# A change to a kernel

A Trainium2 kernel in raw Bass. Each change is traced through the code before it is run; then its result is given, and at the end why.

## The inputs

From the reference program:

~~~python
kernel_name = 'mk_flamingo_gated_d1_seqx_r8_0d9f3b'
~~~

The reference program's inputs, by name, type and shape:

~~~text
x: float32 [16, 64, 256]
ctx_2048: float32 [16, 64, 256]
g_xattn: float32 [1]
g_ffn: float32 [1]
L0_xattn_wq: float32 [256, 2048]
L0_xattn_wk: float32 [256, 512]
L0_xattn_wv: float32 [256, 512]
L0_xattn_wo: float32 [2048, 256]
L0_xattn_wk_ctx: float32 [256, 512]
L0_xattn_wv_ctx: float32 [256, 512]
L0_xattn_q_norm_w: float32 [128]
L0_xattn_k_norm_w: float32 [128]
L0_ffn_gate_w: float32 [256, 768]
L0_ffn_up_w: float32 [256, 768]
L0_ffn_down_w: float32 [768, 256]
L0_ffn_gate_scale: float32 [768]
L0_ffn_up_scale: float32 [768]
L0_ffn_down_scale: float32 [256]
~~~

## The kernel

This version passes the check below. Parts that the changes do not touch are left out, as marked.

~~~python
import math
from contextlib import ExitStack
import numpy as np
import concourse.bass as bass
from concourse import mybir
BATCHES, LEN, HID = 16, 64, 256
HEADS, GROUPS, DIM = 16, 4, 128
FF = 768
P = 128
TILES = BATCHES // 2
STEPS = TILES * GROUPS
HPG = HEADS // GROUPS
GW = HPG * DIM
KC = HID // P
# ... lines 15 to 26 left out
KV_KINDS = ("k_ctx", "k_self", "v_ctx", "v_self")
# ... lines 28 to 32 left out
NATIVE_TILES = {"kv": (3, 3, 3, 3), "q": (3, 3, 3, 3), "o": (3, 3, 3, 3)}
# ... lines 34 to 38 left out
TOKENS_SPLIT_FROM = min(NATIVE_TILES["kv"][1::2] + NATIVE_TILES["q"])
TOKENS_RAW_UNTIL = max(NATIVE_TILES["kv"][1::2] + NATIVE_TILES["q"])
CTX_SPLIT_FROM = min(NATIVE_TILES["kv"][0::2])
FF_LATE = {4 * t + 6 + n: (t, piece) for t in range(TILES) for n, piece in enumerate((0, 1, 2, None))}
# ... lines 43 to 47 left out
def native_output(s):
    return native("o", s % GROUPS, s // GROUPS)
def outputs_split(s):
    return sum(not native_output(i) for i in range(s + 1))
def outputs_raw(s):
    return sum(native_output(i) for i in range(s + 1))
def build(nc, x, ctx_in, wq, wk, wv, wo, wk_ctx, wv_ctx,
# ... lines 55 to 58 left out
    with ExitStack() as stack:
# ... lines 60 to 82 left out
        with nc.sbuf_tensor("kv_raw", [P, 4, KC, GW], f32) as kv_raw, \
                nc.sbuf_tensor("q_raw", [P, GROUPS, KC, GW], f32) as q_raw, \
                nc.sbuf_tensor("o_raw", [P, GROUPS, HPG, HID], f32) as o_raw:
# ... lines 86 to 89 left out
        w_kv = (sb("kv_hi", [P, 4, KC, GW], f32r), kv_lo)
        w_q = (sb("q_hi", [P, GROUPS, KC, GW], f32r), q_lo)
        w_o = (sb("o_hi", [P, GROUPS, HPG, HID], f32r), o_lo)
        split = {"kv": w_kv, "q": w_q, "o": w_o}
        w_ff = sb("w_ff", [P, 2, KC, FF], f16)
# ... lines 95 to 99 left out
        xt = [sb(f"xt_{a}", [P, 2, 2 * KC, P], f32r) for a in ("hi", "lo")]
# ... lines 101 to 112 left out
        ot_raw = sb("ot_raw", [P, HPG, P])
        ot_hi = sb("ot_hi", [P, HPG, P], f32r)
        ot_lo = sb("ot_lo", [P, HPG, P], f32r)
# ... lines 116 to 123 left out
        k_ssq = sb("k_ssq", [P, HPG])
        k_var = sb("k_var", [P, HPG])
        k_inv = sb("k_inv", [P, HPG])
# ... lines 127 to 135 left out
        x2t = [sb(f"x2t_{a}", [P, 2, KC, P], f16) for a in ("hi", "lo")]
# ... lines 137 to 141 left out
        ps_t, ps_q, ps_s, ps_o, ps_f, ps_k, ps_y, ps_p = (
            bank(n) for n in ("ps_transposed", "ps_q", "ps_scores", "ps_attn", "ps_ff", "ps_kv", "ps_y", "ps_probs"))
# ... lines 144 to 159 left out
        xc_turned, xt_raw_ready, xt_hi_ready, xt_lo_ready = (
            sem(n) for n in ("xc_turned", "xt_raw_ready", "xt_hi_ready", "xt_lo_ready"))
        ctx_hi_ready, ctx_lo_ready = sem("ctx_hi_ready"), sem("ctx_lo_ready")
        kv_made = {kind: sem(f"{kind}_made") for kind in KV_KINDS}
# ... lines 164 to 169 left out
        x1_ready, x2_counted, x2_averaged, x2_var_ready, x2_inv_ready, x2_ready, x2_turned, x2_hi_ready, x2_lo_ready = (
            sem(n) for n in ("x1_ready", "x2_counted", "x2_averaged", "x2_var_ready", "x2_inv_ready", "x2_ready",
                             "x2_turned", "x2_hi_ready", "x2_lo_ready"))
# ... lines 173 to 175 left out
        q_made, q_squared, q_cos_ready, q_sin_ready, q_rot_ready, ssq_moved, q_scale_ready, q_turned, qt_ready = (
            sem(n) for n in ("q_made", "q_squared", "q_cos_ready", "q_sin_ready", "q_rot_ready", "ssq_moved",
# ... lines 178 to 181 left out
        attn_made, ot_raw_ready, ot_hi_ready, ot_lo_ready, y_made = (
            sem(n) for n in ("attn_made", "ot_raw_ready", "ot_hi_ready", "ot_lo_ready", "y_made"))
        def step(u, k):
            return u * (2 * GROUPS) + k
        def tile(u, m):
            return u * 2 + m
        def is_step(u, k):
            return not isinstance(u, int) or 0 <= step(u, k) < STEPS
        def is_tile(u, m):
            return not isinstance(u, int) or 0 <= tile(u, m) < TILES
        def run_steps(eng, one_step):
            for k in range(LAST_STEP):
                one_step(0, k)
        def at_step(u, k):
            return step(u, k) if isinstance(u, int) else None
# ... lines 197 to 202 stand in the diff
        def tanh_part(u, m, piece):
            if last_tile(u, m) and piece:
                return probs[:, 2 * piece - 2:2 * piece, :]
            return tanh_g[:, :, :]
        def fuse_part(u, m, piece):
            if last_tile(u, m) and piece:
# ... lines 209 to 212 left out
        def last_tile(u, m):
            return isinstance(u, int) and tile(u, m) == TILES - 1
# ... lines 215 to 217 left out
            return ap.rearrange("p h (f j) -> p h f j", f=2)[:, :, ::-1, :]
        def halves(ap):
            return ap.rearrange("p h (f j) -> p h f j", f=2)
        def over_heads(row):
            return row.unsqueeze(1).broadcast_to([P, HPG, DIM])
        def staged(n):
# ... lines 224 to 234 stand in the diff
        @block.sync
        def _(sp):
            x_rows = x.rearrange("(t p) n -> p t n", p=P)
            out_rows = out.rearrange("(t p) n -> p t n", p=P)
            ctx_cols = ctx_in.rearrange("p (t n) -> p t n", t=TILES)
            kv_parts = [wk_ctx, wk, wv_ctx, wv]
            ff_parts = {"gate": gate_w, "up": up_w, "down": down_w}
            def load_chunk(n):
                kind, i = CHUNKS[n]
                if kind == "kv":
                    sp.dma_start(raw_chunk(kind, i), kv_parts[i]).then_inc(chunk_in[n], 16)
                elif kind == "q":
                    sp.dma_start(raw_chunk(kind, i), wq[i]).then_inc(chunk_in[n], 16)
                elif kind == "o":
                    sp.dma_start(raw_chunk(kind, i), wo[i]).then_inc(chunk_in[n], 16)
                else:
                    sp.dma_start(staged(n), ff_parts[kind][i]).then_inc(chunk_in[n], 16)
            def load_context(t):
                if t >= 2:
                    if native("kv", 0, t - 2):
                        sp.wait_ge(kv_made["k_ctx"], t - 1)
# ... lines 256 to 262 stand in the diff
                sp.wait_ge(result_ready, t + 1)
                sp.dma_start(out_rows[:, t, :], x_sb[:, t, :]).then_inc(out_done, 16)
            sp.dma_start(x_sb[:, 0, :], x_rows[:, 0, :]).then_inc(x0_in, 16)
            sp.dma_start(const[:, C_ID:C_ID + P], constants[:, C_ID:C_ID + P]).then_inc(ident_in, 16)
            load_context(0)
            for n in range(2):
                load_chunk(n)
            sp.dma_start(rope[:, :, :].rearrange("p a n -> p (a n)"),
                         norm_rows.rearrange("(a n) -> a n", a=1).broadcast_to([P, 4 * DIM])).then_inc(rows_in, 16)
            sp.dma_start(const[:, 0:C_ID], constants[:, 0:C_ID]).then_inc(const_in, 16)
            load_chunk(2)
            sp.dma_start(small[:, :], columns).then_inc(small_in, 16)
            for n in range(3, 5):
                load_chunk(n)
            sp.dma_start(x_sb[:, 1, :], x_rows[:, 1, :]).then_inc(x1_in, 16)
            load_context(1)
            for n in range(5, len(CHUNKS)):
                if n == CHUNKS.index(("o", 0)):
                    sp.dma_start(x_sb[:, 2:TILES, :], x_rows[:, 2:TILES, :]).then_inc(x_in, 16)
                load_chunk(n)
            sp.dma_start(down_rows[:, :], down_scale.rearrange("(a n) -> a n", a=1).broadcast_to([P, HID]))\
              .then_inc(down_rows_in, 16)
            for t in range(2, TILES):
                load_context(t)
                if t >= 4:
                    store_tile(t - 4)
            for t in range(TILES - 4, TILES):
                store_tile(t)
# ... lines 291 to 303 stand in the diff
                    last = nc.tensor.matmul(dst, lhs(i), weights[:, i, :], start=(i == 0), stop=(i == KC - 1))
                return last
            def weights_ready(kind, i, t):
                if t == 0:
                    pe.wait_ge(chunk_in[CHUNKS.index((kind, i))], 16)
                if t == NATIVE_TILES[kind][i]:
                    pe.wait_ge(w_lo_ready, SPLIT_ORDER.index((kind, i)) + 1)
            def turn(dst, srcs):
                for i, src in enumerate(srcs):
# ... lines 313 to 345 stand in the diff
                    pe.wait_ge(kc_ready, tile(u, m + 1) + 1)
                    turn(ps_t, [kn[:, h, :] for h in range(GROUPS)]).then_inc(kc_turned, 1)
            def warm_up():
                pe.wait_ge(ones_set, 1)
                for i in range(WARM_MATMULS):
                    nc.tensor.matmul(ps_y[:, 0:WARM_COLS], ones_bf[:, 0:P], ones_bf[:, :], start=(i == 0),
                                     stop=(i == WARM_MATMULS - 1))
            def first_projections():
                pe.wait_ge(xn_ready, 1)
                pe.wait_ge(ident_in, 16)
                turn(ps_t, [xn[:, i * P:(i + 1) * P] for i in range(KC)]).then_inc(xc_turned, 1)
# ... lines 357 to 359 left out
                one_pass(ps_q[:, :], lambda i: xt_raw[:, 0, i, :], q_raw[:, 0]).then_inc(q_made, 1)
# ... lines 361 to 367 left out
            def spread_nan(u, k):
                if at_step(u, k) == NAN_AT:
                    pe.wait_ge(bad_ready, 1)
                    pe.wait_ge(ones_set, 1)
                    for i in range(WIDE):
                        last = nc.tensor.matmul(ps_f[:, 0:1], ones_bf[:, 0:P], ff_bad[:, i:i + 1], start=(i == 0),
                                                stop=(i == WIDE - 1))
                    last.then_inc(nan_spread, 1)
            def feed_forward(u, slot):
                if slot is None:
# ... lines 378 to 400 stand in the diff
                        pe.wait_ge(quant_done, WIDE + 2)
                    if not last_tile(u, ff_m):
                        pe.wait_ge(fuse_ready, tile(u, ff_m) * 3 + 3)
                        pe.wait_ge(fuse_lo_ready, tile(u, ff_m) * 3 + 3)
                    for c in range(FC):
                        if last_tile(u, ff_m):
                            if c % 2 == 0:
                                pe.wait_ge(fuse_ready, tile(u, ff_m) * 3 + c // 2 + 1)
                            last = nc.tensor.matmul(ff_bank(u, ff_m, piece)[:, 0:HID],
                                                    fuse_part(u, ff_m, c // 2)[:, c % 2, :],
                                                    w_down[:, c, :].bitcast(f32), start=(c == 0), stop=(c == FC - 1))
                            continue
                        for a, part in enumerate((fuse_hi, fuse_lo)):
                            last = nc.tensor.matmul(ff_bank(u, ff_m, piece)[:, 0:HID], part[:, c, :], w_down[:, c, :],
                                                    start=(c == 0 and a == 0), stop=(c == FC - 1 and a == 1))
                    last.then_inc(down_made, 1)
            def keys_values(u, k):
                m, j = divmod(k, GROUPS)
                par, nxt = m % 2, (m + 1) % 2
                if is_tile(u, m + 1):
                    kind = KV_KINDS[j]
# ... lines 422 to 433 stand in the diff
                        if j == 1:
                            pe.wait_ge(kc_ready, t1 + 1)
                        if j == 2:
                            pe.wait_ge(ks_squared, t1 + 1)
                        if j == 3:
                            pe.wait_ge(vc_ready, t1 + 1)
                    if is_native:
                        tokens = ctx_t if kind.endswith("ctx") else xt_raw
                        one_pass(kv_bank(u, m + 1, j)[:, :], lambda i: tokens[:, nxt, i, :], kv_raw[:, j])\
# ... lines 443 to 457 stand in the diff
                        pe.wait_ge(x2_lo_ready, tile(u, m - 1) + 1)
                    if j == 0:
                        pe.wait_ge(ks_stored, tile(u, m) + 1)
                    turn(ps_t, [q_rot[:, h, :] for h in range(HPG)]).then_inc(q_turned, 1)
                if is_step(u, k + 1):
                    g1 = (k + 1) % GROUPS
                    p1 = ((k + 1) // GROUPS) % 2
                    if is_step(u, k):
                        pe.wait_ge(q_sin_ready, step(u, k) + 1)
                    if at_step(u, k) == 0:
                        pe.wait_ge(q_squared, 1)
# ... lines 469 to 480 stand in the diff
                    pe.wait_ge(qt_ready, step(u, k) + 1)
                if j == 0 and is_tile(u, m + 1):
                    pe.wait_ge(xn_ready, tile(u, m + 1) + 1)
                    turn(ps_t, [xn[:, i * P:(i + 1) * P] for i in range(KC)]).then_inc(xc_turned, 1)
                if j == 2 and is_tile(u, m - 1):
                    pe.wait_ge(x2_ready, tile(u, m - 1) + 1)
                    turn(ps_t, [x2n[:, i * P:(i + 1) * P] for i in range(KC)]).then_inc(x2_turned, 1)
# ... lines 488 to 490 left out
                if is_step(u, k):
                    if j == 0:
                        pe.wait_ge(ks_stored, tile(u, m) + 1)
                    if isinstance(u, int) and step(u, k) == 0:
                        pe.wait_ge(tables_ready, 6)
                    scores = four(ps_s)
                    for r in range(2):
                        rows = slice(r * LEN, (r + 1) * LEN)
                        nc.tensor.matmul(scores[rows, :, rows], ident_bf[:, rows],
                                         mask[:, :].unsqueeze(1).broadcast_to([P, HPG, LEN]),
                                         start=True, stop=False, skip_group_check=True)
                    for h in range(HPG):
                        for r in range(2):
                            last = nc.tensor.matmul(scores[r * LEN:(r + 1) * LEN, h, :], qt[:, r, h, :],
# ... lines 505 to 515 stand in the diff
                turn_context_keys(u, k)
                keys_values(u, k)
                if j in (1, 2):
                    feed_forward(u, FF_LATE.get(k))
                if is_step(u, k - 1):
                    g0, p0 = (k - 1) % GROUPS, ((k - 1) // GROUPS) % 2
# ... lines 522 to 527 stand in the diff
                                                pt[:, :].rearrange("p (h r l) -> p r h l", h=HPG, r=2)[:, r],
# ... lines 529 to 535 stand in the diff
        @block.scalar
        def _(act):
            def split_weights(u, k):
                for kind, i in SPLIT_AT.get(at_step(u, k), ()):
                    nc.scalar.activation(split[kind][0][:, i].rearrange("p c n -> p (c n)"), raw_chunk(kind, i), ACT.Copy)\
                        .then_inc(w_hi_ready, 1)
            def convert_weights(i):
                kind, c = FF_CHUNKS[i]
                act.wait_ge(quant_ready, i + 1)
                nc.scalar.activation(w_ff[:, ("gate", "up").index(kind), c, :], staged(CHUNKS.index(FF_CHUNKS[i])),
                                     ACT.Copy).then_inc(quant_done, 1)
            def square_heads(src, dst):
                for h in range(HPG):
                    last = nc.scalar.activation(squares[:, h, :], src[:, h * DIM:(h + 1) * DIM], ACT.Square,
                                                accum_out=dst[:, h:h + 1])
                return last
            def fuse_high(u, slot):
                ff_m, piece = slot or (None, None)
                if piece is not None and not last_tile(u, ff_m):
# ... lines 555 to 557 left out
            def copy_values(u, k):
                m, j = divmod(k, GROUPS)
                par, nxt = m % 2, (m + 1) % 2
                if j == 3 and is_tile(u, m + 1):
                    act.wait_ge(kv_made["v_ctx"], tile(u, m + 1) + 1)
                    for c in range(2):
                        last = nc.scalar.activation(values[c * LEN:(c + 1) * LEN, nxt, 1 - c, :],
                                                    kv_bank(u, m + 1, 2)[c * LEN:(c + 1) * LEN, :], ACT.Copy)
                    last.then_inc(vc_ready, 1)
                if j == 0 and is_tile(u, m):
                    act.wait_ge(kv_made["v_self"], tile(u, m) + 1)
                    for r in range(2):
                        last = nc.scalar.activation(values[r * LEN:(r + 1) * LEN, par, r, :],
                                                    kv_bank(u, m, 3)[r * LEN:(r + 1) * LEN, :], ACT.Copy)
                    last.then_inc(vs_ready, 1)
            def square_queries(u, k):
                m, j = divmod(k, GROUPS)
                par, nxt = m % 2, (m + 1) % 2
                if is_step(u, k + 1):
                    act.wait_ge(q_made, step(u, k + 1) + 1)
                    if is_step(u, k):
                        act.wait_ge(ssq_moved, step(u, k) + 1)
# ... lines 580 to 583 left out
                    square_heads(ps_q, ssq).then_inc(q_squared, 1)
            def tanh_gate(u, slot):
                ff_m, piece = slot or (None, None)
                if piece is not None:
# ... lines 588 to 590 left out
                    for i in range(2):
                        c = 2 * piece + i
                        last = nc.scalar.activation(tanh_part(u, ff_m, piece)[:, i, :],
                                                    ff_bank(u, ff_m, piece)[:, i * P:(i + 1) * P], ACT.Tanh,
                                                    scale=tanh_scale[:, c:c + 1])
                    last.then_inc(tanh_ready, 1)
            def one_step(u, k):
                m, j = divmod(k, GROUPS)
                par, nxt = m % 2, (m + 1) % 2
                if is_step(u, k - 2):
                    act.wait_ge(attn_made, step(u, k - 2) + 1)
                    if native_output(step(u, k - 2)):
                        nc.scalar.activation(ot_raw[:, :, :].rearrange("p h (r l) -> p r h l", r=2),
                                             ps_o[:, :].rearrange("p (r h l) -> p r h l", r=2, h=HPG), ACT.Copy)\
                            .then_inc(ot_raw_ready, 1)
                    else:
                        nc.scalar.activation(ot_hi[:, :, :].rearrange("p h (r l) -> p r h l", r=2),
                                             ps_o[:, :].rearrange("p (r h l) -> p r h l", r=2, h=HPG), ACT.Copy)\
                            .then_inc(ot_hi_ready, 1)
                if is_step(u, k):
                    act.wait_ge(q_turned, step(u, k) + 1)
                    nc.scalar.activation(qt[:, :, :, :], ps_t[:, :].rearrange("p (h r l) -> p r h l", h=HPG, r=2),
                                         ACT.Copy).then_inc(qt_ready, 1)
                if j == 1 and is_tile(u, m + 1):
                    t1 = tile(u, m + 1)
                    act.wait_ge(kv_made["k_ctx"], t1 + 1)
                    if is_step(u, k):
                        act.wait_ge(q_squared, step(u, k) + 1)
                    if is_tile(u, m):
                        act.wait_ge(ks_var_ready, t1)
                    square_heads(kv_bank(u, m + 1, 0), k_ssq).then_inc(kc_squared, 1)
# ... lines 622 to 629 left out
                if j == 2 and is_tile(u, m + 1):
                    t1 = tile(u, m + 1)
                    act.wait_ge(ks_roped, t1 + 1)
                    act.wait_ge(kc_var_ready, t1 + 1)
                    act.wait_ge(q_squared if is_step(u, k + 1) else kc_squared,
                                step(u, k + 1) + 1 if is_step(u, k + 1) else t1 + 1)
                    square_heads(kv_bank(u, m + 1, 1), k_ssq).then_inc(ks_squared, 1)
                if j == 0 and is_tile(u, m + 1):
                    act.wait_ge(xc_turned, tile(u, m + 1) + 1)
                    if tile(u, m + 1) < TOKENS_RAW_UNTIL:
                        nc.scalar.activation(xt_raw[:, nxt, :, :].rearrange("p c n -> p (c n)"), ps_t[:, 0:HID], ACT.Copy)\
                            .then_inc(xt_raw_ready, 1)
                    if tile(u, m + 1) >= TOKENS_SPLIT_FROM:
                        nc.scalar.activation(xt[0][:, nxt, 0:KC, :].rearrange("p c n -> p (c n)"), ps_t[:, 0:HID], ACT.Copy)\
                            .then_inc(xt_hi_ready, 1)
                if j == 2 and is_tile(u, m - 1):
                    act.wait_ge(x2_turned, tile(u, m - 1) + 1)
                    nc.scalar.activation(x2t[0][:, (m - 1) % 2, :, :].rearrange("p c n -> p (c n)"), ps_t[:, 0:HID], ACT.Copy)\
                        .then_inc(x2_hi_ready, 1)
# ... lines 649 to 653 left out
                if is_step(u, k - 1):
                    act.wait_ge(probs_turned, step(u, k - 1) + 1)
# ... lines 656 to 669 left out
                if is_step(u, k):
                    act.wait_ge(bias_ready, step(u, k) + 1)
                    for i in range(4):
                        last = nc.scalar.activation(probs[:, i, :], ps_s[:, i * P:(i + 1) * P], ACT.Exp,
                                                    bias=exp_bias[:, i:i + 1], scale=q_scale[:, k % 2, i:i + 1],
                                                    accum_out=row_sum[:, i:i + 1])
                    last.then_inc(exp_ready, 1)
                if j == 3 and is_tile(u, m + 2) and m + 2 >= CTX_SPLIT_FROM:
                    act.wait_ge(ctx_in_sem[par], 16 * ((m + 2) // 2 + 1))
                    if is_tile(u, m):
                        act.wait_ge(kv_made["v_ctx"], tile(u, m) + 1)
                    nc.scalar.activation(xt[0][:, par, KC:2 * KC, :], ctx_t[:, par, :, :], ACT.Copy)\
                        .then_inc(ctx_hi_ready, 1)
            def first_keys():
                act.wait_ge(xc_turned, 1)
                nc.scalar.activation(xt_raw[:, 0, :, :].rearrange("p c n -> p (c n)"), ps_t[:, 0:HID], ACT.Copy)\
                    .then_inc(xt_raw_ready, 1)
                act.wait_ge(kv_made["k_ctx"], 1)
                square_heads(kv_bank(0, 0, 0), k_ssq).then_inc(kc_squared, 1)
                act.wait_ge(kv_made["k_self"], 1)
                act.wait_ge(kc_squared, 1)
                act.wait_ge(kc_var_ready, 1)
                square_heads(kv_bank(0, 0, 1), k_ssq).then_inc(ks_squared, 1)
# ... lines 693 to 705 left out
                square_heads(ps_q, ssq).then_inc(q_squared, 1)
# ... lines 707 to 709 left out
        def _(dve):
            def as_f32(ap):
                return ap.bitcast(f32)
            def split_weights(u, k):
                for kind, i in SPLIT_AT.get(at_step(u, k), ()):
                    dve.wait_ge(w_hi_ready, SPLIT_ORDER.index((kind, i)) + 1)
                    tiles = NATIVE_TILES[kind][i]
                    if kind == "kv":
                        dve.wait_ge(kv_made[KV_KINDS[i]], tiles)
                    elif kind == "q":
                        dve.wait_ge(q_made, (tiles - 1) * GROUPS + i + 1)
                    else:
                        dve.wait_ge(y_made, (tiles - 1) * GROUPS + i + 1)
# ... lines 723 to 777 left out
            def down_row_scale():
# ... lines 779 to 781 left out
                nc.vector.tensor_scalar(down_rows[:, :], down_rows[:, :], tanh_gates[:, 1:2], ps_f[:, 0:1],
                                        ALU.mult, ALU.add).then_inc(scales_ready, 1)
            def rotate_queries(u, k):
                m, j = divmod(k, GROUPS)
                par, nxt = m % 2, (m + 1) % 2
                if is_step(u, k + 1):
                    dve.wait_ge(q_squared, step(u, k + 1) + 1)
                    if is_step(u, k):
                        dve.wait_ge(q_turned, step(u, k) + 1)
                    nc.vector.tensor_tensor(q_rot[:, :, :], four(ps_q), over_heads(rope[:, 0, :]), ALU.mult)\
                        .then_inc(q_cos_ready, 1)
                    if is_step(u, k):
                        dve.wait_ge(q_rot_ready, step(u, k) + 1)
                    nc.vector.tensor_tensor(halves(q_sin[:, :, :]), rotated(four(ps_q)), halves(over_heads(rope[:, 1, :])),
                                            ALU.mult).then_inc(q_sin_ready, 1)
            def gate_and_fuse(u, slot):
                if slot is None:
                    return
                ff_m, piece = slot
                if piece is not None:
# ... lines 802 to 804 left out
                    nc.vector.scalar_tensor_tensor(gated.rearrange("p a n -> p (a n)"),
                                                   gated.rearrange("p a n -> p (a n)"), 1.0,
                                                   ff_bank(u, ff_m, piece)[:, 0:2 * P], ALU.add, ALU.mult).then_inc(gated_ready, 1)
                    dve.wait_ge(gated_ready, count)
                    if piece > 0 and not last_tile(u, ff_m):
                        dve.wait_ge(fuse_lo_ready, count - 1)
                    elif piece == 0 and is_tile(u, ff_m - 1):
                        dve.wait_ge(result_ready, tile(u, ff_m))
                    for i in range(2):
                        c = 2 * piece + i
                        last = nc.vector.scalar_tensor_tensor(fuse_part(u, ff_m, piece)[:, i, :], gated[:, i, :],
                                                              fuse_scale[:, c:c + 1],
                                                              ff_bank(u, ff_m, piece)[:, (2 + i) * P:(3 + i) * P],
                                                              ALU.mult, ALU.mult)
                    last.then_inc(fuse_ready, 1)
                if piece is None:
                    dve.wait_ge(down_made, tile(u, ff_m) + 1)
                    if not last_tile(u, ff_m):
                        dve.wait_ge(fuse_lo_ready, tile(u, ff_m) * 3 + 3)
                    nc.vector.tensor_tensor(down_y, ff_bank(u, ff_m, piece)[:, 0:HID], down_rows[:, :], ALU.mult)\
                        .then_inc(down_scaled, 1)
                    if last_tile(u, ff_m):
                        dve.wait_ge(down_scaled, tile(u, ff_m) + 1)
                        nc.vector.tensor_tensor(x_tile(u, ff_m), down_y, x_tile(u, ff_m), ALU.add)\
                            .then_inc(result_ready, 1)
            def attention_low(u, k):
                if is_step(u, k - 2) and not native_output(step(u, k - 2)):
                    dve.wait_ge(ot_hi_ready, outputs_split(step(u, k - 2)))
                    nc.vector.tensor_tensor(ot_lo[:, :, :].rearrange("p h (r l) -> p r h l", r=2),
                                            ps_o[:, :].rearrange("p (r h l) -> p r h l", r=2, h=HPG),
                                            as_f32(ot_hi[:, :, :]).rearrange("p h (r l) -> p r h l", r=2), ALU.subtract)\
                        .then_inc(ot_lo_ready, 1)
            def one_step(u, k):
                m, j = divmod(k, GROUPS)
                par, nxt = m % 2, (m + 1) % 2
                if at_step(u, k) not in SHORT_OF_VECTOR:
                    attention_low(u, k)
# ... lines 842 to 855 left out
                if j == 1 and is_tile(u, m + 1):
                    t1 = tile(u, m + 1)
                    dve.wait_ge(kc_squared, t1 + 1)
                    if is_tile(u, m):
                        dve.wait_ge(ks_inv_ready, t1)
                    nc.vector.tensor_scalar(k_var[:, :], k_ssq[:, :], 1.0 / DIM, RMS_EPS, ALU.mult, ALU.add)\
                        .then_inc(kc_var_ready, 1)
                gate_and_fuse(u, FF_LATE.get(k - 1))
                if j == 2 and is_tile(u, m + 1):
                    t1 = tile(u, m + 1)
                    dve.wait_ge(kv_made["k_self"], t1 + 1)
                    dve.wait_ge(kc_turned, t1 + 1)
                    nc.vector.tensor_tensor(k_cos[:, :, :], four(kv_bank(u, m + 1, 1)), over_heads(rope[:, 2, :]), ALU.mult)
                    nc.vector.tensor_tensor(halves(k_sin[:, :, :]), rotated(four(kv_bank(u, m + 1, 1))),
                                            halves(over_heads(rope[:, 3, :])), ALU.mult).then_inc(ks_roped, 1)
                if j == 1 and is_tile(u, m + 1):
# ... lines 872 to 874 left out
                    nc.vector.tensor_tensor(kn[:, :, :], four(kv_bank(u, m + 1, 0)),
                                            k_inv[:, :].unsqueeze(2).broadcast_to([P, HPG, DIM]), ALU.mult).then_inc(kc_ready, 1)
                rotate_queries(u, k)
                if j == 2 and is_tile(u, m - 1):
                    dve.wait_ge(x2_hi_ready, tile(u, m - 1) + 1)
                    nc.vector.tensor_tensor(x2t[1][:, (m - 1) % 2, :, :].rearrange("p c n -> p (c n)"), ps_t[:, 0:HID],
# ... lines 881 to 887 stand in the diff
                if j == 2 and is_tile(u, m + 1):
                    dve.wait_ge(ks_squared, tile(u, m + 1) + 1)
                    dve.wait_ge(kc_inv_ready, tile(u, m + 1) + 1)
                    nc.vector.tensor_scalar(k_var[:, :], k_ssq[:, :], 1.0 / DIM, RMS_EPS, ALU.mult, ALU.add)\
                        .then_inc(ks_var_ready, 1)
                if at_step(u, k) in SHORT_OF_VECTOR:
                    attention_low(u, k)
                if is_step(u, k):
                    dve.wait_ge(scores_made, step(u, k) + 1)
                    nc.vector.tensor_reduce(row_max[:, :], four(ps_s), AX.X, ALU.max).then_inc(max_ready, 1)
                    dve.wait_ge(max_ready, step(u, k) + 1)
                    dve.wait_ge(q_scale_ready, step(u, k) + 1)
# ... lines 900 to 907 left out
                if j == 1 and is_tile(u, m - 1):
                    count = tile(u, m - 1) + 1
                    dve.wait_ge(y_made, step(u, k - 2) + 1)
                    nc.vector.scalar_tensor_tensor(x_tile(u, m - 1), ps_y[:, 0:HID], tanh_gates[:, 0:1], x_tile(u, m - 1),
                                                   ALU.mult, ALU.add).then_inc(x1_ready, 1)
                    dve.wait_ge(x1_ready, count)
                    nc.vector.bn_stats(x2_stats[:, :], x_tile(u, m - 1)).then_inc(x2_counted, 1)
                    dve.wait_ge(x2_counted, count)
                if is_step(u, k + 1):
                    if is_step(u, k):
                        dve.wait_ge(q_scale_ready, step(u, k) + 1)
# ... lines 919 to 933 left out
                split_weights(u, k)
                if at_step(u, k) in ROUND_AT:
                    rounding_constant(ROUND_AT[step(u, k)])
                if is_step(u, k):
                    dve.wait_ge(exp_ready, step(u, k) + 1)
                    nc.vector.reciprocal(row_inv[:, :], row_sum[:, :]).then_inc(inv_ready, 1)
# ... lines 940 to 946 stand in the diff
                    round_weights(ROUND_AT[step(u, k)])
                if at_step(u, k) in ROUND_AT:
                    out_of_range(ROUND_AT[step(u, k)])
            def normalize(t):
                dve.wait_ge(x0_in if t == 0 else x1_in, 16)
                nc.vector.bn_stats(ln_stats[:, :], x_sb[:, t, :]).then_inc(ln_counted, 1)
# ... lines 953 to 963 left out
            def first_keys_and_queries():
                by_head = k_inv[:, :].unsqueeze(2).broadcast_to([P, HPG, DIM])
# ... lines 966 to 969 left out
                nc.vector.tensor_tensor(kn_first[:, :, :], four(kv_bank(0, 0, 0)), by_head, ALU.mult).then_inc(kc_ready, 1)
# ... lines 971 to 974 left out
                nc.vector.tensor_tensor(k_cos[:, :, :], four(kv_bank(0, 0, 1)), over_heads(rope[:, 2, :]), ALU.mult)
                nc.vector.tensor_tensor(halves(k_sin[:, :, :]), rotated(four(kv_bank(0, 0, 1))),
# ... lines 977 to 982 left out
                dve.wait_ge(q_made, 1)
                nc.vector.tensor_tensor(q_rot[:, :, :], four(ps_q), over_heads(rope[:, 0, :]), ALU.mult)\
                    .then_inc(q_cos_ready, 1)
                nc.vector.tensor_tensor(halves(q_sin[:, :, :]), rotated(four(ps_q)), halves(over_heads(rope[:, 1, :])),
# ... lines 987 to 998 left out
        def _(pool):
            def inverse_root(dst, src):
                return nc.gpsimd.tensor_tensor(dst, src, minus_half[:, 0:src.shape[1]], ALU.pow)
            def fuse_rest(u, slot):
                if slot is None:
                    return
                ff_m, piece = slot
                if piece is not None and not last_tile(u, ff_m):
# ... lines 1007 to 1011 left out
                if piece is None and not last_tile(u, ff_m):
# ... lines 1013 to 1021 left out
            def one_step(u, k):
                m, j = divmod(k, GROUPS)
                if j == 1 and is_tile(u, m + 1):
                    t1 = tile(u, m + 1)
                    pool.wait_ge(kc_var_ready, t1 + 1)
                    if is_tile(u, m):
                        pool.wait_ge(ks_ready, t1)
                    inverse_root(k_inv[:, :], k_var[:, :]).then_inc(kc_inv_ready, 1)
                fuse_rest(u, FF_LATE.get(k - 1))
                if j == 2 and is_tile(u, m + 1):
                    t1 = tile(u, m + 1)
                    pool.wait_ge(ks_roped, t1 + 1)
                    nc.gpsimd.tensor_tensor(k_cos[:, :, :], k_cos[:, :, :], k_sin[:, :, :], ALU.add)\
                        .then_inc(ks_added, 1)
                if is_step(u, k + 1):
                    pool.wait_ge(q_sin_ready, step(u, k + 1) + 1)
# ... lines 1038 to 1041 left out
                if j == 2 and is_tile(u, m + 1):
                    t1 = tile(u, m + 1)
                    pool.wait_ge(ks_var_ready, t1 + 1)
                    pool.wait_ge(kc_ready, t1 + 1)
                    inverse_root(k_inv[:, :], k_var[:, :]).then_inc(ks_inv_ready, 1)
                    pool.wait_ge(ks_added, t1 + 1)
                    pool.wait_ge(ks_inv_ready, t1 + 1)
# ... lines 1049 to 1051 left out
                if is_step(u, k + 1):
                    pool.wait_ge(ssq_moved, step(u, k + 1) + 1)
                    if is_step(u, k - 1):
                        pool.wait_ge(exp_ready, step(u, k - 1) + 1)
# ... lines 1056 to 1066 left out
                if is_step(u, k):
                    pool.wait_ge(inv_ready, step(u, k) + 1)
# ... lines 1069 to 1143 left out
~~~

## The check

Each version is built for the chip and then run in the instruction-level simulator with its race detector on. The run must end, and the outputs must be finite and agree with the reference within bounds. A version can fail by a data race, a semaphore race, a deadlock, NaN or inf, wrong values, a read of memory that it has not written, or a refusal by the build. The simulator fills memory that was never written with NaN and refuses most reads of bytes that still belong to an earlier tile. The race detector takes semaphore waits and drains, with what follows from them, as order. Queue order serves between TensorE's matmuls and transposes, except in the row-tile case below; on another engine it does not order a compute instruction's write after an earlier compute instruction's read, whatever the distance. It also counts as data races, when nothing orders them, two engines on one PSUM bank and 32-partition quadrant, reads included; two matmuls from different row tiles of one tiling mode into one bank and quadrant; and two Pool instructions in which different Q7 cores both read or both write the same 16 partitions, the cores being counted from each operand's start partition. A wait on an engine's compute instruction covers its earlier compute instructions. Most reads of SBUF or PSUM bytes last written under another tensor's name are refused, padding included.

## Change 1, to the kernel above

~~~diff
--- before.py
+++ after.py
@@ -197,6 +197,8 @@
         def kv_bank(u, m, j):
             return (ps_k, ps_f, ps_o, ps_p)[j] if first_tile(u, m) else ps_k
         def ff_bank(u, m, piece):
+            if tile(u, m) == TILES - 2 and piece == 2:
+                return ps_q
             return {0: ps_f, 1: ps_k, 2: ps_s, None: ps_q}[piece] if last_tile(u, m) else ps_f
         def projects_late(u, k):
             return isinstance(u, int) and (step(u, k) < 2 * GROUPS or step(u, k) >= STEPS - GROUPS)
@@ -224,11 +226,10 @@
             return stage[:, FF_CHUNKS.index(CHUNKS[n]), :]
         def raw_chunk(kind, i):
             return raw[kind][:, i].rearrange("p c n -> p (c n)")
-        def tokens_ready(eng, t, is_native):
-            if is_native:
-                eng.wait_ge(xt_raw_ready, t + 1)
-            else:
-                eng.wait_ge(xt_lo_ready, t - TOKENS_SPLIT_FROM + 1)
+        def tokens_split(t):
+            return t - TOKENS_SPLIT_FROM + 1
+        def context_split(t):
+            return t - CTX_SPLIT_FROM + 1
         def x_tile(u, m):
             return x_sb[:, tile(u, m), :]
         block = stack.enter_context(nc.Block())
@@ -256,7 +257,7 @@
                     if native("kv", 2, t - 2):
                         sp.wait_ge(kv_made["v_ctx"], t - 1)
                     if t - 2 >= CTX_SPLIT_FROM:
-                        sp.wait_ge(ctx_lo_ready, t - 2 - CTX_SPLIT_FROM + 1)
+                        sp.wait_ge(ctx_lo_ready, context_split(t - 2))
                 sp.dma_start(ctx_t[:, t % 2, :, :].rearrange("p c n -> p (c n)"), ctx_cols[:, t, :])\
                   .then_inc(ctx_in_sem[t % 2], 16)
             def store_tile(t):
@@ -291,13 +292,13 @@
             sp.wait_ge(out_done, 16 * TILES)
         @block.tensor
         def _(pe):
-            def three_passes(dst, lhs, rhs, terms):
-                n, passes = 0, [(0, 0), (0, 1), (1, 0)]
-                for i in range(terms):
-                    for a, b in passes:
-                        last = nc.tensor.matmul(dst, lhs(a, i), rhs(b, i), start=(n == 0),
-                                                stop=(n == 3 * terms - 1))
-                        n += 1
+            def high_passes(dst, lhs, rhs):
+                for i in range(KC):
+                    for b in range(2):
+                        nc.tensor.matmul(dst, lhs(0, i), rhs(b, i), start=(i == 0 and b == 0), stop=False)
+            def low_passes(dst, lhs, rhs):
+                for i in range(KC):
+                    last = nc.tensor.matmul(dst, lhs(1, i), rhs(0, i), start=False, stop=(i == KC - 1))
                 return last
             def one_pass(dst, lhs, weights):
                 for i in range(KC):
@@ -313,33 +314,35 @@
                     last = nc.tensor.matmul(dst[:, i * P:(i + 1) * P], src, ident, start=True, stop=True,
                                             is_transpose=True)
                 return last
-            def output_projection(u, k):
-                m, j = divmod(k, GROUPS)
+            def output_high(u, k):
                 if is_step(u, k - 2):
-                    g0 = (k - 2) % GROUPS
-                    m0 = (k - 2) // GROUPS
-                    s0 = step(u, k - 2)
+                    s0, g0, m0 = k - 2, (k - 2) % GROUPS, (k - 2) // GROUPS
                     weights_ready("o", g0, m0)
+                    if g0 == 0 and is_tile(u, m0 - 1):
+                        pe.wait_ge(x1_ready, tile(u, m0))
                     if native_output(s0):
                         pe.wait_ge(ot_raw_ready, outputs_raw(s0))
+                        for h in range(HPG):
+                            last = nc.tensor.matmul(ps_y[:, 0:HID], ot_raw[:, h, :], o_raw[:, g0, h, :],
+                                                    start=(g0 == 0 and h == 0), stop=(g0 == GROUPS - 1 and h == HPG - 1))
+                        last.then_inc(y_made, 1)
                     else:
-                        pe.wait_ge(ot_lo_ready, outputs_split(s0))
-                    if g0 == 0 and is_tile(u, m0 - 1):
-                        pe.wait_ge(x1_ready, tile(u, m0))
-                    ot = (ot_hi, ot_lo)
-                    n = 0
+                        pe.wait_ge(ot_hi_ready, outputs_split(s0))
+                        for h in range(HPG):
+                            for b in range(2):
+                                nc.tensor.matmul(ps_y[:, 0:HID], ot_hi[:, h, :], w_o[b][:, g0, h, :],
+                                                 start=(g0 == 0 and h == 0 and b == 0), stop=False)
+            def output_low(u, k):
+                if is_step(u, k - 2) and not native_output(k - 2):
+                    s0, g0 = k - 2, (k - 2) % GROUPS
+                    pe.wait_ge(ot_lo_ready, outputs_split(s0))
                     for h in range(HPG):
-                        if native_output(s0):
-                            last = nc.tensor.matmul(ps_y[:, 0:HID], ot_raw[:, h, :], o_raw[:, g0, h, :],
-                                                    start=(g0 == 0 and h == 0),
-                                                    stop=(g0 == GROUPS - 1 and h == HPG - 1))
-                            continue
-                        for a, b in ((0, 0), (0, 1), (1, 0)):
-                            last = nc.tensor.matmul(ps_y[:, 0:HID], ot[a][:, h, :], w_o[b][:, g0, h, :],
-                                                    start=(g0 == 0 and n == 0),
-                                                    stop=(g0 == GROUPS - 1 and n == 3 * HPG - 1))
-                            n += 1
+                        last = nc.tensor.matmul(ps_y[:, 0:HID], ot_lo[:, h, :], w_o[0][:, g0, h, :], start=False,
+                                                stop=(g0 == GROUPS - 1 and h == HPG - 1))
                     last.then_inc(y_made, 1)
+            def output_projection(u, k):
+                output_high(u, k)
+                output_low(u, k)
             def turn_context_keys(u, k):
                 m, j = divmod(k, GROUPS)
                 if j == 1 and is_tile(u, m + 1):
@@ -378,23 +381,25 @@
                     return
                 ff_m, piece = slot
                 if piece is not None:
-                    pe.wait_ge(x2_lo_ready, tile(u, ff_m) + 1)
+                    pe.wait_ge(x2_hi_ready, tile(u, ff_m) + 1)
                     if tile(u, ff_m) == 0 and piece == 0:
                         pe.wait_ge(quant_done, WIDE)
                         pe.wait_ge(scales_ready, 3)
                     if piece == 0 and is_tile(u, ff_m - 1):
                         pe.wait_ge(down_scaled, tile(u, ff_m))
-                    elif piece > 0 and not last_tile(u, ff_m):
+                    elif piece > 0 and ff_bank(u, ff_m, piece) is ps_f:
                         pe.wait_ge(fuse_ready, tile(u, ff_m) * 3 + piece)
                     bank_f = ff_bank(u, ff_m, piece)
-                    for i, (w, c) in enumerate(((0, 2 * piece), (0, 2 * piece + 1), (1, 2 * piece), (1, 2 * piece + 1))):
-                        n = 0
-                        for kc in range(KC):
-                            for a in range(2):
-                                last = nc.tensor.matmul(bank_f[:, i * P:(i + 1) * P],
-                                                        w_ff[:, w, kc, c * P:(c + 1) * P], x2t[a][:, ff_m % 2, kc, :],
-                                                        start=(n == 0), stop=(n == 2 * KC - 1))
-                                n += 1
+                    blocks = ((0, 2 * piece), (0, 2 * piece + 1), (1, 2 * piece), (1, 2 * piece + 1))
+                    for a in range(2):
+                        if a == 1:
+                            pe.wait_ge(x2_lo_ready, tile(u, ff_m) + 1)
+                        for i, (w, c) in enumerate(blocks):
+                            for kc in range(KC):
+                                last = nc.tensor.matmul(bank_f[:, i * P:(i + 1) * P], w_ff[:, w, kc, c * P:(c + 1) * P],
+                                                        x2t[a][:, ff_m % 2, kc, :],
+                                                        start=(a == 0 and i == 0 and kc == 0),
+                                                        stop=(a == 1 and kc == KC - 1), skip_group_check=True)
                     last.then_inc(ff_made, 1)
                 if piece is None:
                     if tile(u, ff_m) == 0:
@@ -422,12 +427,14 @@
                     t1 = tile(u, m + 1)
                     is_native = native("kv", j, t1)
                     weights_ready("kv", j, t1)
-                    if kind.endswith("self"):
-                        tokens_ready(pe, t1, is_native)
+                    if is_native and kind.endswith("self"):
+                        pe.wait_ge(xt_raw_ready, t1 + 1)
                     elif is_native:
                         pe.wait_ge(ctx_in_sem[nxt], 16 * (t1 // 2 + 1))
+                    elif kind.endswith("self"):
+                        pe.wait_ge(xt_hi_ready, tokens_split(t1))
                     else:
-                        pe.wait_ge(ctx_lo_ready, t1 - CTX_SPLIT_FROM + 1)
+                        pe.wait_ge(ctx_hi_ready, context_split(t1))
                     if t1 > 0:
                         if j == 0:
                             pe.wait_ge(vs_ready, t1)
@@ -443,15 +450,23 @@
                             .then_inc(kv_made[kind], 1)
                         return
                     base = KC if kind.endswith("ctx") else 0
-                    three_passes(kv_bank(u, m + 1, j)[:, :], lambda a, i: xt[a][:, nxt, base + i, :],
-                                 lambda b, i: w_kv[b][:, j, i, :], KC).then_inc(kv_made[kind], 1)
+                    tokens, weights = (lambda a, i: xt[a][:, nxt, base + i, :]), (lambda b, i: w_kv[b][:, j, i, :])
+                    high_passes(kv_bank(u, m + 1, j)[:, :], tokens, weights)
+                    if kind.endswith("self"):
+                        pe.wait_ge(xt_lo_ready, tokens_split(t1))
+                    else:
+                        pe.wait_ge(ctx_lo_ready, context_split(t1))
+                    low_passes(kv_bank(u, m + 1, j)[:, :], tokens, weights).then_inc(kv_made[kind], 1)
             def one_step(u, k):
                 m, j = divmod(k, GROUPS)
                 par, nxt = m % 2, (m + 1) % 2
                 if is_step(u, k):
                     pe.wait_ge(q_rot_ready, step(u, k) + 1)
                     if j == 1 and is_tile(u, m + 1):
-                        tokens_ready(pe, tile(u, m + 1), tile(u, m + 1) < TOKENS_SPLIT_FROM)
+                        if tile(u, m + 1) >= TOKENS_SPLIT_FROM:
+                            pe.wait_ge(xt_lo_ready, tokens_split(tile(u, m + 1)))
+                        else:
+                            pe.wait_ge(xt_raw_ready, tile(u, m + 1) + 1)
                     if j == 2 and is_tile(u, m + 1):
                         pe.wait_ge(kc_stored, tile(u, m + 1) + 1)
                     if j == 3 and is_tile(u, m - 1):
@@ -469,12 +484,15 @@
                     q_tile = tile(u, (k + 1) // GROUPS)
                     is_native = native("q", g1, q_tile)
                     weights_ready("q", g1, q_tile)
-                    tokens_ready(pe, q_tile, is_native)
                     if is_native:
+                        pe.wait_ge(xt_raw_ready, q_tile + 1)
                         one_pass(ps_q[:, :], lambda i: xt_raw[:, p1, i, :], q_raw[:, g1]).then_inc(q_made, 1)
                     else:
-                        three_passes(ps_q[:, :], lambda a, i: xt[a][:, p1, i, :], lambda b, i: w_q[b][:, g1, i, :], KC)\
-                            .then_inc(q_made, 1)
+                        tokens, weights = (lambda a, i: xt[a][:, p1, i, :]), (lambda b, i: w_q[b][:, g1, i, :])
+                        pe.wait_ge(xt_hi_ready, tokens_split(q_tile))
+                        high_passes(ps_q[:, :], tokens, weights)
+                        pe.wait_ge(xt_lo_ready, tokens_split(q_tile))
+                        low_passes(ps_q[:, :], tokens, weights).then_inc(q_made, 1)
                 if not projects_late(u, k):
                     output_projection(u, k)
                 if is_step(u, k):
@@ -505,11 +523,15 @@
                                                     kt[:, par, j, 2 * r:2 * r + 2, :],
                                                     start=False, stop=(h == HPG - 1), skip_group_check=True)
                     last.then_inc(scores_made, 1)
+                if at_step(u, k) == STEPS:
+                    feed_forward(u, FF_LATE.get(k))
                 if is_step(u, k - 1):
                     pe.wait_ge(probs_ready, step(u, k - 1) + 1)
                     turn(ps_p, [probs[:, i, :] for i in range(4)]).then_inc(probs_turned, 1)
                 if projects_late(u, k):
-                    output_projection(u, k)
+                    output_high(u, k)
+                    if at_step(u, k) != STEPS:
+                        output_low(u, k)
                 spread_nan(u, k)
                 if j in (0, 3) and at_step(u, k) != STEPS:
                     feed_forward(u, FF_LATE.get(k))
@@ -522,6 +544,8 @@
                     pe.wait_ge(pt_ready, step(u, k - 1) + 1)
                     if g0 == 0:
                         pe.wait_ge(vs_ready, tile(u, (k - 1) // GROUPS) + 1)
+                    if at_step(u, k) == STEPS:
+                        pe.wait_ge(ot_lo_ready, outputs_split(k - 2))
                     for r in range(2):
                         last = nc.tensor.matmul(ps_o[:, r * 256:(r + 1) * 256],
                                                 values[:, p0, r, g0 * DIM:(g0 + 1) * DIM],
@@ -529,7 +553,7 @@
                                                 start=True, stop=True)
                     last.then_inc(attn_made, 1)
                 if at_step(u, k) == STEPS:
-                    feed_forward(u, FF_LATE.get(k))
+                    output_low(u, k)
             warm_up()
             first_projections()
             run_steps(pe, one_step)
@@ -881,7 +905,7 @@
                                             x2t[0][:, (m - 1) % 2, :, :].rearrange("p c n -> p (c n)"),
                                             ALU.subtract).then_inc(x2_lo_ready, 1)
                 if j == 0 and is_tile(u, m + 1) and tile(u, m + 1) >= TOKENS_SPLIT_FROM:
-                    dve.wait_ge(xt_hi_ready, tile(u, m + 1) - TOKENS_SPLIT_FROM + 1)
+                    dve.wait_ge(xt_hi_ready, tokens_split(tile(u, m + 1)))
                     nc.vector.tensor_tensor(xt[1][:, nxt, 0:KC, :].rearrange("p c n -> p (c n)"), ps_t[:, 0:HID],
                                             as_f32(xt[0][:, nxt, 0:KC, :].rearrange("p c n -> p (c n)")), ALU.subtract)\
                         .then_inc(xt_lo_ready, 1)
@@ -940,7 +964,7 @@
                 if at_step(u, k) == NAN_AT + 1:
                     down_row_scale()
                 if j == 3 and is_tile(u, m + 2) and m + 2 >= CTX_SPLIT_FROM:
-                    dve.wait_ge(ctx_hi_ready, m + 2 - CTX_SPLIT_FROM + 1)
+                    dve.wait_ge(ctx_hi_ready, context_split(m + 2))
                     nc.vector.tensor_tensor(xt[1][:, par, KC:2 * KC, :], ctx_t[:, par, :, :],
                                             as_f32(xt[0][:, par, KC:2 * KC, :]), ALU.subtract).then_inc(ctx_lo_ready, 1)
                 if at_step(u, k) in ROUND_AT:
~~~

### Trace

1. The hunks, in order.
- `ff_bank`: tile 6 (TILES-2), piece 2 goes to `ps_q`.
- `tokens_ready` is removed; `tokens_split` and `context_split` only compute indices. The sync hunk is a renaming.
- `three_passes` becomes `high_passes` and `low_passes` (`xt`, `w_kv`, `w_q`; banks `ps_k`, `ps_q`).
- `output_projection` is divided into `output_high` and `output_low` (`ot_hi`, `ot_lo`, `ps_y`, `y_made`).
- `feed_forward`: pass `a` becomes outermost, there is one start per bank, the `x2_hi_ready` wait comes first and `x2_lo_ready` second; the `fuse_ready` wait now depends on the bank.
- `keys_values` and the query projection: hi wait, high passes, lo wait, low passes.
- Step 32 on TensorE: `feed_forward` moves ahead of the probability transposes, a wait on `ot_lo_ready` is added before the attention matmuls, and `output_low` moves after them.
- Two VectorE waits are renamed.

2. Index helpers. `TOKENS_SPLIT_FROM` = 3 and `CTX_SPLIT_FROM` = 3. `tokens_split(3)` = 1 and `tokens_split(7)` = 5, the same numbers as the removed formulas. `load_context(5)` waits for `context_split(3)` = 1, as before. Nothing changes there.

3. High and low passes. With KC = 2, `high_passes` issues (hi,hi) and (hi,lo) for i = 0 and 1, with start only on the first. `low_passes` adds (lo,hi) twice, with stop on the last. Nothing else enters that bank between the two calls, so the same six products are summed. First split tile, t1 = 3, k = 8: `pe.wait_ge(ctx_hi_ready, 1)`; ScalarE raises it at k = 7, where m + 2 = 3. `ctx_lo_ready` is raised by VectorE at the end of k = 7. At k = 9, `k_self` waits for `xt_hi_ready` 1, raised at k = 8. Both lo waits stand before the reads of `xt[1]`.

4. Can `xt` be overwritten too early? ScalarE waits for `kv_made["v_ctx"]` before the context half is rewritten, and that increment now sits on the last low matmul, after all reads. The token half is rewritten after `xc_turned`, issued by TensorE after the older projections; the Trainium skill's TensorE page says that matmuls start and complete in program order. Step j == 1 still waits for `xt_lo_ready` before `ps_t` is reused. This closes.

5. `ps_q` at the query projection: `pe.wait_ge(q_sin_ready, step(u, k) + 1)` still precedes, and VectorE waited for `q_squared` before reading. The bank is free before the first high pass.

6. `feed_forward` accumulation. The first matmul (a = 0, i = 0, kc = 0) has start. By the Trainium skill's PSUM page a `first_mm` matmul clears the bits of the whole 2 KiB bank on its quadrants; here all 128 partitions are written. Blocks 1 to 3 start with clear bits and overwrite, kc = 1 adds, and all of a = 1 adds. No second start clears a partial sum, so the values hold. `x2t[0]` is covered by `x2_hi_ready`, `x2t[1]` by the `x2_lo_ready` wait at a == 1.

7. Tile 6 in the new bank. `FF_LATE` gives tile 6 pieces 0, 1, 2, None at k = 30, 31, 32, 33, and tile 7 at 34 to 37. At k = 32 TensorE writes `ps_q`. Its previous content is step 31's query, made at k = 30; TensorE waited for `q_rot_ready` 32 at k = 31, which follows `q_sin_ready` and thus `q_squared`. Both readers are finished. The next writer of `ps_q` is tile 7's down projection at k = 37, after `fuse_ready` 22 or more, past tile 6's reads by VectorE.

8. Does the dropped `fuse_ready` wait for piece 2 expose anything else? `ps_f` is not written by piece 2, and the down projection at k = 33 waits for `fuse_ready` 21. `tanh_g` is one buffer that ScalarE rewrites for piece 2 while VectorE may still read piece 1 in `fuse_part`'s computation. Formerly `ff_made` carried that order through TensorE. ScalarE's waits in `tanh_gate` and its call positions are left out, so this stays undecided.

9. `output_high` and `output_low` at ordinary steps. At k = 14 s0 = 12, the first split output: `outputs_split(12)` = 1, `ot_hi_ready` 1, eight matmuls, then `ot_lo_ready` 1, four matmuls and `y_made`. At k < 14 the native branch increments `y_made` and `output_low` does nothing. Over one tile, start comes at g0 = 0 on the first high matmul and stop at g0 = 3. At k = 28 to 31 high and low run one after the other, before the attention matmuls. One `y_made` increment per step remains.

10. Step 32, the order on TensorE: `feed_forward` (tile 6, piece 2); transposes of `probs`; `output_high` for s0 = 30 reading `ot_hi`; `pe.wait_ge(ot_lo_ready, outputs_split(30))` = 19; the attention matmuls of step 31 into `ps_o`, `attn_made` becoming 32; then `output_low` reading `ot_lo[:, h, :]` of step 30, with `y_made` becoming 31. The `ps_o` overwrite is protected: VectorE's read of `ps_o` for step 30 ended with `ot_lo_ready` 19, and ScalarE's read came before it.

11. Is `ot_hi` safe at k = 33? ScalarE waits for `attn_made` 32 and writes `ot_hi` for s0 = 31. `output_high` at k = 32 reads `ot_hi` before the attention matmuls, so its reads are covered by that increment. This closes.

12. Is `ot_lo` safe at k = 33? VectorE's `attention_low(0, 33)` runs `dve.wait_ge(ot_hi_ready, outputs_split(31))` = 20 and writes the single buffer `ot_lo`. `ot_hi_ready` 20 follows from ScalarE's copy, which needs only `attn_made` 32. That increment belongs to a matmul issued before `output_low` of k = 32. The chain therefore covers TensorE's work only up to the attention matmuls; the four reads of `ot_lo` for step 30 come after. Formerly the whole projection preceded `attn_made`, and so this chain protected `ot_lo`.

13. Could another wait order it? The first increment from TensorE after those reads is `y_made` 31, on the last `output_low` matmul. The printed VectorE wait on it at k = 33 is `dve.wait_ge(y_made, step(u, k - 2) + 1)` = 32, which stands after both possible places of `attention_low`. It also depends on `ot_lo` of step 31, so it cannot come earlier. `gate_and_fuse` at k = 33 follows tile 6 piece 2, issued before the attention matmuls. ScalarE's wait at the head of k = 33 is only `attn_made`. The steps' own work under `is_step(u, 32)` or `is_step(u, 33)` is absent, so no printed line gives the order. Lines 842 to 855, if they follow the call, come too late. A write to SBUF by VectorE and a read by TensorE are unordered.

14. Any deadlock before that? At k = 32 the new wait for `ot_lo_ready` 19 needs VectorE's `attention_low(0, 32)`, fed by `attn_made` 31 from k = 31. The moved feed-forward needs only `x2` of tile 6, turned at k = 30. No cycle appears, and the run reaches step 33.

15. Weighing. Bank moves, accumulation bits and hi/lo waits close. The open `tanh_g` order would also be a data race if it failed. The definite fault is `ot_lo` between step 32's `output_low` and step 33's `attention_low`: the timing may well give right numbers, since four matmuls are likely to finish before a ScalarE copy and a VectorE subtraction, yet nothing orders the pair. The forecast is a data race on `ot_lo`.

Verdict before the run: it fails with a data race (chance of passing: 6 in 100).

### Result

The version failed with a data race.

~~~text
RaceCondition: Single-core race (core 0)
WRITE(ot_lo) without proper synchronization with prior op READ(ot_lo) which is PE instruction #1718, but this WRITE is only synchronized with PE instructions through #1717.
Prior Instruction I-2362 :  PE Matmult wait:S[ot_lo_ready]>=19 out=[dt.float32@ps_y_set:[[512, 128], [1, 256]]] in=[dt.float32r@o_hi_set+2048:[[4096, 128], [1, 256]], dt.float32r@ot_lo_set:[[512, 128], [1, 128]]] start_tensor_calc=False stop_tensor_calc=False tile_size=(128, 128) tile_position=(0, 0) 
Current Instruction I-4439 : DVE TensorTensor wait:S[ot_hi_ready]>=20 out=[dt.float32r@ot_lo_set:[[512, 128], [64, 2], [128, 4], [1, 64]]] in=[dt.float32@ps_attn_set:[[512, 128], [1, 512]], dt.float32@ot_hi_set:[[512, 128], [64, 2], [128, 4], [1, 64]]] op=AluOpType.subtract  update:S[ot_lo_ready]++1
~~~

## Trying a fix

Steps 12 and 13 found it: PE #1718 is the first `ot_lo` read in step 32's `output_low`; #1717 ends the attention matmuls; I-4439 is step 33's `attention_low`. VectorE must await `y_made` 31 there; this keeps the late `output_low`. No other printed place shows this slip.

~~~diff
--- before.py
+++ after.py
@@ -855,4 +855,6 @@
                 if is_step(u, k - 2) and not native_output(step(u, k - 2)):
                     dve.wait_ge(ot_hi_ready, outputs_split(step(u, k - 2)))
+                    if at_step(u, k) == STEPS + 1:
+                        dve.wait_ge(y_made, step(u, k - 2))
                     nc.vector.tensor_tensor(ot_lo[:, :, :].rearrange("p h (r l) -> p r h l", r=2),
                                             ps_o[:, :].rearrange("p (r h l) -> p r h l", r=2, h=HPG),
~~~

At k = 33 the wait is for `y_made` 31, raised by the last `output_low` matmul of step 32, so all four reads of `ot_lo` precede the write. That projection needs only `ot_lo_ready` 19 beyond the attention matmuls, so no cycle arises. Increment 32 needs `ot_lo_ready` 20 and follows the wait. The remaining risk is the undecided `tanh_g` order of step 8, likely carried by left-out waits. Chance of passing: 82 in 100.

The patched version passed the check.

The patched version passed, though it was not run on a chip. The wait cures the fault: the write now follows the last read of `ot_lo`, and no earlier step gains a wait. It gives up the overlap of step 32's `output_low` with step 33's subtraction and with what VectorE issues after it. The forecast's "likely carried by left-out waits" is a guess; the run shows only that no race on `tanh_g` was reported.

## Why change 1 failed

The rule that decides the case is the check's: only semaphore waits and drains, with what follows from them, order two engines. Before the change, the whole projection stood before the attention matmuls, so `attn_made` covered its reads of `ot_lo`.

The hazard is real on a chip too: the Trainium skill's architecture overview calls unsynchronised access by two engines a real hazard. The failing version was not run on a chip.

The trace in hindsight. Step 12 decided it, and step 13 excluded another order; both hold.

Step 8 stayed undecided because it rested on left-out lines: the order of the `tanh_g` writes. The patched version keeps the same feed-forward lines and passed, so the check found no race there; the message itself says nothing of it. The bank, accumulation and wait reasoning of steps 3 to 7 is likewise undisturbed by that pass. Step 14 holds: the run reached step 33.

To carry over. When an engine's compute reads of a buffer are moved behind the instruction whose increment used to cover them, follow the next writer's waits back and check that one of them still leads to an increment on the last read, or on a later compute instruction or drain of the same engine.
